# A change to a kernel

A Trainium2 kernel in raw Bass. Each change is traced through the code before it is run; then its result is given, and at the end why.

## The inputs

From the reference program:

~~~python
kernel_name = 'mk_audio_tower_d1_tok_audfeat512_r4_056e57'
~~~

The reference program's inputs, by name, type and shape:

~~~text
x: float32 [64, 64, 7]
L0_tok_W: float32 [128, 4680]
L0_tok_b: float32 [128]
L0_attn_w_qkv: float32 [1536, 128]
L0_attn_u_qkv: float32 [128]
L0_attn_sigma_qkv: float32 []
L0_attn_w_out: float32 [128, 512]
L0_attn_b_out: float32 [128]
L0_attn_u_out: float32 [512]
L0_attn_sigma_out: float32 []
L0_attn_temperature: float32 []
L0_ffn_gate_w: float32 [8, 128]
L0_ffn_w1: float32 [8, 512, 128]
L0_ffn_w2: float32 [8, 128, 512]
L0_ffn_w3: float32 [8, 512, 128]
L0_ffn_sw1: float32 [512, 128]
L0_ffn_sw2: float32 [128, 512]
~~~

## The kernel

This version passes the check below. Parts that the changes do not touch are left out, as marked.

~~~python
from contextlib import ExitStack
import concourse.bass as bass
from concourse import mybir
F32 = mybir.dt.float32
F32R = mybir.dt.float32r
BF16 = mybir.dt.bfloat16
I32 = mybir.dt.int32
U32 = mybir.dt.uint32
ALU = mybir.AluOpType
ACT = mybir.ActivationFunctionType
AX = mybir.AxisListType.X
P = 128
SEQS, LEN, CHANNELS = 64, 64, 8
TILES = SEQS * LEN // P
DIM = 128
HEADS, HEAD_DIM = 8, 64
PAIRS = HEADS // 2
INNER = HEADS * HEAD_DIM
EXPERTS, HIDDEN = 8, 512
HC = HIDDEN // P
SORTED = TILES + EXPERTS - 1
ROW = DIM + 1
C2 = CHANNELS * CHANNELS
C3 = C2 * CHANNELS
LOW = 1 + CHANNELS + C2
UC = C3 // P
EPS = 1e-5
NO_TOKEN = 1 << 20
GROUP = 4
GROUPS = TILES // GROUP
FILL = SORTED // 3
SMALL_STEPS, NORM_STEPS, ROUTE_STEPS = 15, 11, 21
SQUARED_STEP = 7
def spread(ap, axis, shape):
    return ap.unsqueeze(axis).to_broadcast(shape)
def build(nc, x_next, x_prev, w_low, w_high, tok_b, wqkv_t, wqkv, u_qkv, wout_t, wout, u_out, b_out,
          scalars, gate_t, w13_t, w2_t, sw1_t, sw2_t, square, mask_c, steps, out):
    with ExitStack() as ctx:
        def sb(name, shape, dt=F32):
            return ctx.enter_context(nc.sbuf_tensor(name, shape, dt))
        def sem(name):
            return ctx.enter_context(nc.semaphore(name))
# ... lines 43 to 46 left out
        w13 = sb("w13", [P, EXPERTS, 2 * HIDDEN])
# ... lines 48 to 54 stand in the diff
                yield flat[:, at:at + size]
                at += size
        in_c = TILES * CHANNELS
        whigh_in, wqkvT_in, wqkv_sb, wlow_in = parts(
            w13[:].rearrange("p e n -> p (e n)"), UC * CHANNELS * DIM, 3 * INNER, 3 * INNER, CHANNELS * DIM)
# ... lines 60 to 67 stand in the diff
        fill = fill.rearrange("p (t r) -> p t r", r=ROW)
        t3, t4 = (t.rearrange("p (t c) -> p t c", c=CHANNELS) for t in (t3, t4))
        uq = sb("uq", [P, 1])
        woutT = sb("woutT", [P, PAIRS, DIM])
        uo = sb("uo", [P, PAIRS])
        bout = sb("bout", [P, DIM])
# ... lines 74 to 84 stand in the diff
        rev_expert = stepc[:, 0:EXPERTS]
        tile_edges = stepc[:, EXPERTS:EXPERTS + TILES]
        tile_index = stepc[:, EXPERTS + TILES:]
        v = sb("v", [P, TILES, CHANNELS])
        vh = sb("vh", [P, TILES, CHANNELS])
        levels = sb("levels", [P, TILES * (LOW + C2)])
# ... lines 91 to 98 stand in the diff
        utl = sb("utl", [P, UC, P], F32R)
        lowth = sb("lowth", [LOW, P], F32R)
        lowtl = sb("lowtl", [LOW, P], F32R)
        z = sb("z", [P, CHANNELS, DIM])
# ... lines 103 to 122 stand in the diff
        powers = sb("powers", [P, 2])
        scrap = sb("scrap", [P, 1])
        x2t = sb("x2t", [P, P])
        x2n = sb("x2n", [P, DIM])
        logits = sb("logits", [P, TILES, EXPERTS])
# ... lines 128 to 131 left out
        fac = sb("fac", [P, 8])
        def taker(*hosts):
            parts = [[t, 0] for t in hosts]
            def take(*shape):
                size = 1
                for n in shape:
                    size *= n
                for part in parts:
                    flat, at = part
                    if at + size <= flat.shape[1]:
                        part[1] = at + size
                        ap = flat[:, at:at + size]
                        names = "abcd"[:len(shape)]
                        if len(shape) == 1:
                            return ap
                        return ap.rearrange(f"p ({' '.join(names)}) -> p {' '.join(names)}",
# ... lines 148 to 161 stand in the diff
        best = sb("best", [P, 2, TILES])
        tot = late(EXPERTS, TILES)
# ... lines 164 to 168 left out
        pos_f = late(TILES)
        pos = sb("pos", [P, TILES], U32)
# ... lines 171 to 183 stand in the diff
        ids = sb("ids", [P, SORTED], U32)
        rowsT = late(2, P)
        act = late_wide(2, HIDDEN)
# ... lines 187 to 196 stand in the diff
        filled, fill_sent = sem("fill_written"), sem("fill_sent")
        consts_cast = sem("consts_cast")
# ... lines 199 to 220 stand in the diff
        rooted = [sem("ln1_rooted"), sem("ln2_rooted")]
        powers_set = sem("powers_set")
# ... lines 223 to 229 stand in the diff
        out_sent = [sem(f"out_sent{n}") for n in range(GROUPS)]
# ... lines 231 to 239 left out
        def _(sp):
# ... lines 241 to 250 left out
            sp.dma_start(woutT[:], wout_t).then_inc(ld_att, 16)
            sp.dma_start(bout[:], b_out).then_inc(ld_att, 16)
            sp.dma_start(gateT[:], gate_t).then_inc(ld_att, 16)
            sp.dma_start(wqkv_sb, wqkv).then_inc(ld_sn, 16)
            sp.dma_start(wout_sb, wout).then_inc(ld_sn, 16)
            sp.dma_start(uq[:], u_qkv).then_inc(ld_sn, 16)
# ... lines 257 to 270 stand in the diff
                sp.dma_start(x2T_dram[:, bass.ds(t * P, P)], x2t[:]).then_inc(x2T_sent, 16)
# ... lines 272 to 304 left out
        def _(pool):
# ... lines 306 to 314 stand in the diff
            def level3(s, first=False):
                if not first:
                    pool.wait_ge(u4_psum, s)
                shape = [P, 1, C2, CHANNELS]
# ... lines 319 to 374 stand in the diff
            pool.wait_ge(x2_kept, TILES)
# ... lines 376 to 391 left out
        def _(a):
            A = nc.scalar
            for c in range(UC):
                a.wait_ge(ld_sig[c], 16)
# ... lines 396 to 408 stand in the diff
                A.copy(low_tile[:], low[:, bass.ds(s, 1), :].rearrange("p o a -> p (o a)")).then_inc(low_ready, 1)
            def features_hi(s):
                a.wait_ge(u4_psum, s + 1)
                A.copy(uth[:].rearrange("p c t -> p (c t)"), B[0][:]).then_inc(u4_hi, 1)
# ... lines 413 to 419 stand in the diff
                    a.wait_ge(x2T_sent, 16 * t)
                A.copy(x2t[:], B[4][:, 0:P]).then_inc(x2T_sb, 1)
            def keep_x2(t):
# ... lines 423 to 469 stand in the diff
            with a.Fori(2, TILES - 3) as i:
                iteration(i, True, True)
# ... lines 472 to 476 left out
            def x_group_hi(g, k, first=False):
                if not first:
# ... lines 479 to 494 stand in the diff
# ... lines 495 to 527 left out
        def _(d):
# ... lines 529 to 555 left out
            for n in range(TILES // per):
                s2 = B[2 + n][:].rearrange("p (t c) -> p t c", c=C2)
                ts = slice(n * per, (n + 1) * per)
                for into in (low[:, ts, 1 + CHANNELS:LOW], g3[:, ts, :]):
# ... lines 560 to 567 stand in the diff
                return V.tensor_tensor(out_, x_, hi.bitcast(F32), ALU.subtract).then_inc(done, 1)
            for c in range(UC):
                d.wait_ge(w_hi, c + 1)
# ... lines 571 to 578 stand in the diff
# ... lines 579 to 582 left out
            d.wait_ge(norm_mm, 1)
# ... lines 584 to 604 left out
            def one(ap):
                return ap.rearrange("p o c -> p (o c)")
            def carry():
                V.tensor_copy(scrap[:], ones[:, 0:1])
            def layer_norm(n, done, t, src, dst):
# ... lines 610 to 614 left out
                V.tensor_scalar(rstd[:, n, 0:1], meanvar[:, n, 1:2], EPS, None, ALU.add).then_inc(done, 1)
                d.wait_ge(rooted[n], t + 1)
                return V.tensor_scalar(dst, src, meanvar[:, n, 0:1], rstd[:, n, 1:2], ALU.subtract, ALU.mult)
            def weigh(s, half, first=False):
# ... lines 619 to 625 stand in the diff
            def tile_h(t):
                return one(h[:, bass.ds(t, 1), :])
            def first_norm(t):
                d.wait_ge(h_psum, t + 1)
                V.tensor_tensor(tile_h(t), B[3][:, P:P + DIM], tokb[:], ALU.add).then_inc(h_read, 1)
                d.wait_ge(h_read, t + 1)
                carry()
# ... lines 633 to 646 stand in the diff
                    .then_inc(h2_done, 1)
            def second_norm(t, first=False):
                if not first:
                    d.wait_ge(x2_kept, t)
                    d.wait_ge(x2T_psum, t)
                d.wait_ge(h2_done, t + 1)
                carry()
                layer_norm(1, ln2, t, tile_h(t), x2n[:]).then_inc(x2_ready, 1)
# ... lines 655 to 692 stand in the diff
# ... lines 693 to 695 left out
            x_lo(0)
# ... lines 697 to 714 stand in the diff
                remainder(xgl[k], xg_in[:, k, :], xgh[:, k, :], xg_lo)
# ... lines 716 to 755 left out
            rstep(V.tensor_tensor(upt[:], spread(end_t, 1, se), spread(tile_index, 2, se), ALU.is_le))
# ... lines 757 to 785 stand in the diff
                d.wait_ge(rows_in[k], (j - k) * 8 + 16)
                V.tensor_copy(ids[:, bass.ds(j, 1)], rows[:, k, DIM:ROW].bitcast(U32)).then_inc(id_kept, 1)
            def gate(j, k):
                d.wait_ge(silu_done, j + 1)
                V.tensor_tensor(hid[:, k, :], act[:, k, :], B[2 + 2 * k][:], ALU.mult).then_inc(hid_done, 1)
# ... lines 791 to 808 left out
        def _(pe):
            T = nc.tensor
            def mm(out_, lhsT, rhs, start=True, stop=True):
# ... lines 812 to 817 stand in the diff
            pe.wait_ge(small, 3)
            per = 512 // C2
            for n in range(TILES // per):
                last = mm(B[2 + n][:], before, e2[:, n * per:(n + 1) * per, :].rearrange("p t c -> p (t c)"))
# ... lines 822 to 827 stand in the diff
            for c in range(PAIRS):
                last = mm(B[6][:, nq:nq + 1], woutT[:, c, :], uo[:, c:c + 1], c == 0, c == PAIRS - 1)
            last.then_inc(norm_mm, 1)
# ... lines 831 to 833 left out
            for c in range(PAIRS):
                last = mm(B[7][:, 1 + c:2 + c], wout_sb[:, col(c)], wu[:, nq:nq + 1])
# ... lines 836 to 850 stand in the diff
                    if not first:
                        pe.wait_ge(z_sb, 2 * s - 1)
                    pe.wait_ge(u4_hi, 2 * s + 2)
                    pe.wait_ge(u4_lo, 2 * s + 2)
                for n in range(lo, hi):
                    half_, c = divmod(n, UC + 1)
                    bank, cols = B[1 + half_][:], col(half_, 512)
                    if c < UC:
                        uh, ul, wh_, wl_ = uth[:, c, :], utl[:, c, :], whigh[:, 0, c, cols], whigh[:, 1, c, cols]
                    else:
                        uh, ul, wh_, wl_ = lowth[:], lowtl[:], wlow[:, 0, cols], wlow[:, 1, cols]
                    mm(bank, uh, wh_, c == 0, False)
                    mm(bank, uh, wl_, False, False)
                    last = mm(bank, ul, wh_, False, c == UC)
# ... lines 865 to 878 stand in the diff
                return mm(out_, lhs[1], rhs[0], False, True)
            def x2_columns(t):
                pe.wait_ge(x2_ready, t + 1)
                T.transpose(B[4][:, 0:P], x2n[:], ident).then_inc(x2T_psum, 1)
# ... lines 883 to 977 stand in the diff
            features(2, 1)
# ... lines 979 to 983 left out
            iteration(TILES - 1, False, False, False)
# ... lines 985 to 991 stand in the diff
                    if not first:
                        pe.wait_ge(gelu_done, g * HC + (c + 1 - HC))
# ... lines 994 to 1008 stand in the diff
            mm(B[6][:, 0:TILES * EXPERTS], below, oh[:].rearrange("p t e -> p (t e)"))
            mm(B[7][:, 0:TILES * EXPERTS], ones, oh[:].rearrange("p t e -> p (t e)")).then_inc(rank_psum, 1)
# ... lines 1011 to 1101 left out
    same = n[:, None] // LEN == n[None, :] // LEN
# ... lines 1103 to 1138 left out
~~~

## The check

Each version is built for the chip and then run in the instruction-level simulator with its race detector on. The run must end, and the outputs must be finite and agree with the reference within bounds. A version can fail by a data race, a semaphore race, a deadlock, NaN or inf, wrong values, a read of memory that it has not written, or a refusal by the build. The simulator fills memory that was never written with NaN and refuses most reads of bytes that still belong to an earlier tile. The race detector takes semaphore waits and drains, with what follows from them, as order. Queue order serves between TensorE's matmuls and transposes, except in the row-tile case below; on another engine it does not order a compute instruction's write after an earlier compute instruction's read, whatever the distance. It also counts as data races, when nothing orders them, two engines on one PSUM bank and 32-partition quadrant, reads included; two matmuls from different row tiles of one tiling mode into one bank and quadrant; and two Pool instructions in which different Q7 cores both read or both write the same 16 partitions, the cores being counted from each operand's start partition. A wait on an engine's compute instruction covers its earlier compute instructions. Most reads of SBUF or PSUM bytes last written under another tensor's name are refused, padding included.

## Change 1, to the kernel above

~~~diff
--- before.py
+++ after.py
@@ -48,7 +48,8 @@
         whigh = sb("whigh", [P, 2, UC, CHANNELS * DIM], F32R)
         wlow = sb("wlow", [LOW, 2, CHANNELS * DIM], F32R)
         tokb = sb("tokb", [P, DIM])
-        wqkvT = sb("wqkvT", [P, 2, 3 * INNER], F32R)
+        qkw = sb("qkw", [P, HEADS, DIM])
+        vow = sb("vow", [P, 2, HEADS * DIM], F32R)
         def parts(flat, *sizes):
             at = 0
             for size in sizes:
@@ -60,8 +61,8 @@
         whigh_in = whigh_in.rearrange("p (c n) -> p c n", c=UC)
         wqkv_sb = wqkv_sb.rearrange("p (c d) -> p c d", d=DIM)
         wlow_in = wlow_in[0:LOW, :]
-        e2, xn_in, xp_in, wout_sb, sw1_in, sw2_in = parts(
-            h[:].rearrange("p t d -> p (t d)"), TILES * C2, in_c, in_c, INNER, HIDDEN, HIDDEN)
+        e2, xn_in, xp_in, wout_sb, sw1_in = parts(
+            h[:].rearrange("p t d -> p (t d)"), TILES * C2, in_c, in_c, INNER, HIDDEN)
         e2 = e2.rearrange("p (t a) -> p t a", a=C2)
         xn_in, xp_in = (t.rearrange("p (t c) -> p t c", c=CHANNELS) for t in (xn_in, xp_in))
         fill, t3, t4 = parts(x2[:].rearrange("p t r -> p (t r)"), FILL * ROW, in_c, in_c)
@@ -74,11 +75,9 @@
         scal = sb("scal", [P, 3])
         gateT = sb("gateT", [P, EXPERTS])
         sw1 = sb("sw1", [P, 2, HIDDEN], F32R)
-        sw2 = sb("sw2", [P, 2, HC, DIM], F32R)
+        sw2 = sb("sw2", [P, HC, DIM])
         sq = sb("sq", [P, 5, P])
         ident, before, upto, below, ones = (sq[:, n, :] for n in range(5))
-        before_r = sb("before_r", [P, P], F32R)
-        upto_r = sb("upto_r", [P, P], F32R)
         ident_b = sb("ident_b", [P, P], BF16)
         mask = sb("mask", [P, C3], BF16)
         stepc = sb("stepc", [P, EXPERTS + TILES + SORTED])
@@ -91,8 +90,6 @@
         low = levels[:, 0:TILES * LOW].rearrange("p (t a) -> p t a", a=LOW)
         g3 = levels[:, TILES * LOW:].rearrange("p (t a) -> p t a", a=C2)
         e3 = sb("e3", [P, C3])
-        e3h = sb("e3h", [P, C3], F32R)
-        e3l = sb("e3l", [P, C3], F32R)
         g4 = sb("g4", [P, C3])
         low_tile = sb("low_tile", [P, LOW])
         uth = sb("uth", [P, UC, P], F32R)
@@ -103,20 +100,16 @@
         maskf = z[:].rearrange("p c d -> p (c d)")[:, 0:C3]
         z4 = sb("z4", [P, 4, DIM])
         z1 = sb("z1", [P, DIM])
-        z1h = sb("z1h", [P, DIM], F32R)
-        z1l = sb("z1l", [P, DIM], F32R)
         xn = sb("xn", [P, DIM])
+        xT = sb("xT", [P, P])
         xTh = sb("xTh", [P, P], F32R)
         xTl = sb("xTl", [P, P], F32R)
-        qz = sb("qz", [P, PAIRS, 2, 2, LEN])
-        kT = sb("kT", [P, PAIRS, P])
-        vv = sb("vv", [P, HEADS, HEAD_DIM + 1])
+        xqk = sb("xqk", [P, PAIRS, 2, 2, LEN])
+        xvo = sb("xvo", [P, HEADS, DIM])
         rowmax = sb("rowmax", [P, HEADS])
         prob = sb("prob", [P, HEADS, LEN])
-        rinv = sb("rinv", [P, HEADS])
+        rinv = sb("rinv", [P, 2, HEADS])
         pz = sb("pz", [P, PAIRS, 2, 2, LEN])
-        on = sb("on", [P, HEADS, HEAD_DIM])
-        oT = sb("oT", [P, PAIRS, P])
         stats = sb("stats", [P, 2, 6])
         meanvar = sb("meanvar", [P, 2, 2])
         rstd = sb("rstd", [P, 2, 2])
@@ -148,14 +141,12 @@
                                             **dict(zip(names, shape)))
                 raise AssertionError("no room")
             return take
-        def flat4(t):
-            return t[:].rearrange("p a b c d -> p (a b c d)")
         tail = sb("tail", [P, 2 * HIDDEN])[:]
-        late = taker(levels[:, EXPERTS * HC * DIM:], e3[:], g4[:], vv[:].rearrange("p a b -> p (a b)"),
-                     on[:].rearrange("p a b -> p (a b)"), oT[:].rearrange("p a b -> p (a b)"),
-                     kT[:].rearrange("p a b -> p (a b)"), prob[:].rearrange("p a b -> p (a b)"),
-                     z4[:].rearrange("p a b -> p (a b)"))
-        late_wide = taker(z[:].rearrange("p c d -> p (c d)"), flat4(qz), flat4(pz), tail)
+        late = taker(levels[:, EXPERTS * HC * DIM:], e3[:], g4[:], xvo[:].rearrange("p a b -> p (a b)"),
+                     prob[:].rearrange("p a b -> p (a b)"), z4[:].rearrange("p a b -> p (a b)"))
+        wide = (z[:].rearrange("p c d -> p (c d)"), xqk[:].rearrange("p a b c d -> p (a b c d)"),
+                pz[:].rearrange("p a b c d -> p (a b c d)"), tail)
+        late_wide = taker(*wide)
         w2 = levels[:, 0:EXPERTS * HC * DIM].rearrange("p (e c d) -> p e c d", e=EXPERTS, c=HC)
         oh = late(TILES, EXPERTS)
         pick = late(TILES, EXPERTS)
@@ -171,13 +162,10 @@
         upt = late(SORTED, EXPERTS)
         exp_f = late(SORTED)
         exp_i = sb("exp_i", [P, SORTED], I32)
-        wh = whigh[:].rearrange("p s c n -> p (s c n)")
-        half = HC * GROUP * P
-        ghh = [wh[:, (2 * k) * half:(2 * k + 1) * half].rearrange("p (c t) -> p c t", c=HC) for k in range(2)]
-        ghl = [wh[:, (2 * k + 1) * half:(2 * k + 2) * half].rearrange("p (c t) -> p c t", c=HC) for k in range(2)]
-        gelu = late_wide(2, GROUP * P)
+        gelu_take = taker(*wide)
+        gelu = [[gelu_take(GROUP * P) for c in range(HC)] for k in range(2)]
         xg_in = sb("xg_in", [P, 2, GROUP * P])
-        late_r = taker(wqkvT[:].rearrange("p s n -> p (s n)"))
+        late_r = taker(vow[:].rearrange("p s n -> p (s n)"))
         xgh = late_r(2, GROUP * P)
         xgl = [late_r(GROUP * P), uth[:].rearrange("p c t -> p (c t)")]
         rows = late(2, ROW)
@@ -187,10 +175,7 @@
         hid = late_wide(2, HIDDEN)
         hidT = late_wide(2, HC, P)
         y = late(2, DIM)
-        b56 = ctx.enter_context(nc.psum_tensor("bank56", [P, 2, 512], F32))
-        B = {n: ctx.enter_context(nc.psum_tensor(f"bank{n}", [P, 512], F32)) for n in (0, 1, 2, 3, 4, 7)}
-        B[5], B[6] = b56[:, 0, :], b56[:, 1, :]
-        heads_out = b56[:, :, 0:4 * (HEAD_DIM + 1)].rearrange("p b (h e) -> p b h e", h=4)
+        B = [ctx.enter_context(nc.psum_tensor(f"bank{n}", [P, 512], F32)) for n in range(8)]
         ld_x, ld_c, ld_sn, ld_att, ld_ffn, ld_sw = (
             sem(f"loaded_{n}") for n in ("x", "const", "norms", "attention", "experts", "shared"))
         ld_sig = [sem(f"loaded_signature{c}") for c in range(UC + 1)]
@@ -199,22 +184,21 @@
         pads_zeroed = sem("pads_zeroed")
         ids_written = sem("ids_written")
         w_hi, w_lo = sem("signature_weights_hi"), sem("signature_weights_lo")
-        q_hi, q_lo = sem("qkv_weights_hi"), sem("qkv_weights_lo")
+        ww_psum, ww_hi, ww_lo, qkw_sb = (sem("weight_products_psum"), sem("value_out_weights_hi"),
+                                         sem("value_out_weights_lo"), sem("query_key_weights"))
         sw_hi, sw_lo = sem("shared_weights_hi"), sem("shared_weights_lo")
         small, s1_psum, s2_psum = sem("small_levels"), sem("s1_psum"), sem("s2_psum")
         norm_root, norm_mm, norm_step, exp_temp = (sem("norm_root"), sem("norm_matmul"), sem("norm_step"),
                                                    sem("exp_temperature"))
-        e3_ready, e3_hi, e3_lo, low_ready = sem("e3_ready"), sem("e3_hi"), sem("e3_lo"), sem("low_ready")
+        e3_ready, low_ready = sem("e3_ready"), sem("low_ready")
         u4_psum, u4_hi, u4_lo = sem("u4_psum"), sem("u4_hi"), sem("u4_lo")
         y_psum, z_sb, tree, h_psum, h_read = sem("y_psum"), sem("z_sb"), sem("tree"), sem("h_psum"), sem("h_read")
         ln1, ln2, xn_ready, xT_psum = sem("ln1"), sem("ln2"), sem("xn_ready"), sem("xT_psum")
         xT_hi, xT_lo = sem("xT_hi"), sem("xT_lo")
-        q_psum, k_psum, v_psum = sem("q_psum"), sem("k_psum"), sem("v_psum")
-        q_sb, k_sb, v_sb = sem("q_sb"), sem("k_sb"), sem("v_sb")
+        g_psum, g_sb, vo_psum, vo_sb = sem("xqk_psum"), sem("xqk_sb"), sem("xvo_psum"), sem("xvo_sb")
         s_psum, soft, shifted, exp_done = sem("scores_psum"), sem("row_max"), sem("shifted"), sem("exp_done")
+        summed, normalised = sem("row_sums"), sem("probabilities")
         p_psum, pA_sb, pB_sb = sem("probT_psum"), sem("probT_first_seq"), sem("probT_second_seq")
-        o_psum, o_inv, on_ready, oT_psum, o_sb = (sem("o_psum"), sem("o_inverse"), sem("o_normalised"),
-                                                  sem("oT_psum"), sem("o_sb"))
         h_biased, att_psum, h2_done = sem("h_biased"), sem("attention_psum"), sem("h2_done")
         x2_ready, x2T_psum, x2T_sb, x2_kept = sem("x2_ready"), sem("x2T_psum"), sem("x2T_sb"), sem("x2_kept")
         lg_psum, lg_sb = sem("logits_psum"), sem("logits_sb")
@@ -223,7 +207,6 @@
         route, rank_psum, pos_ready, scattered = (sem("route_step"), sem("rank_psum"), sem("pos_ready"),
                                                   sem("scattered"))
         xg_hi, xg_lo, gelu_done = sem("x_group_hi"), sem("x_group_lo"), sem("gelu_done")
-        gh_hi, gh_lo = sem("gelu_hi"), sem("gelu_lo")
         up_psum, down_psum, added = sem("up_psum"), sem("down_psum"), sem("added")
         x2T_sent = sem("x2T_sent")
         xg_loaded = [sem(f"x_group_loaded{n}") for n in range(2)]
@@ -257,14 +240,14 @@
             sp.dma_start(uo[:], u_out).then_inc(ld_sn, 16)
             sp.dma_start(scal[:], scalars).then_inc(ld_sn, 16)
             sp.dma_start(sw1_in, sw1_t).then_inc(ld_sw, 16)
-            sp.dma_start(sw2_in.rearrange("p (c d) -> p c d", c=HC), sw2_t).then_inc(ld_sw, 16)
+            sp.dma_start(sw2[:], sw2_t).then_inc(ld_sw, 16)
             sp.wait_ge(filled, 1)
             for n in range(SORTED // FILL):
                 sp.dma_start(sorted_rows[n * FILL * P:(n + 1) * FILL * P, :].rearrange("(t p) r -> p t r", p=P),
                              fill).then_inc(fill_sent, 16)
             sp.wait_ge(w_lo, UC + 1)
-            sp.wait_ge(q_lo, 1)
             sp.wait_ge(norm_mm, 2)
+            sp.wait_ge(ww_psum, 4)
             sp.dma_start(w13[:], w13_t).then_inc(ld_ffn, 16)
             def spill(t):
                 sp.wait_ge(x2T_sb, t + 1)
@@ -306,9 +289,7 @@
             nc.gpsimd.memset(powers[:, 0:1], -0.5).then_inc(powers_set, 1)
             nc.gpsimd.memset(powers[:, 1:2], 0.5).then_inc(powers_set, 1)
             pool.wait_ge(powers_set, 2)
-            nc.gpsimd.memset(qz[:], 0.0).then_inc(pads_zeroed, 1)
             nc.gpsimd.memset(pz[:], 0.0).then_inc(pads_zeroed, 1)
-            nc.gpsimd.memset(vv[:, :, HEAD_DIM:], 1.0).then_inc(pads_zeroed, 1)
             nc.gpsimd.memset(fill[:, :, 0:DIM], 0.0)
             nc.gpsimd.memset(fill[:, :, DIM:ROW].bitcast(I32), NO_TOKEN).then_inc(filled, 1)
             G = nc.gpsimd
@@ -319,56 +300,41 @@
                 def by3(t):
                     return t[:].rearrange("p (o a c) -> p o a c", o=1, c=CHANNELS)
                 G.tensor_tensor(by3(e3), spread(low[:, bass.ds(s, 1), 1 + CHANNELS:LOW], 3, shape),
-                                spread(v[:, bass.ds(s, 1), :], 2, shape), ALU.mult).then_inc(e3_ready, 1)
+                                spread(v[:, bass.ds(s, 1), :], 2, shape), ALU.mult)
                 G.tensor_tensor(by3(g4), spread(g3[:, bass.ds(s, 1), :], 3, shape),
-                                spread(vh[:, bass.ds(s, 1), :], 2, shape), ALU.mult)
-            def level3_rest(s):
-                pool.wait_ge(e3_hi, s + 1)
-                G.tensor_tensor(e3l[:], e3[:], e3h[:].bitcast(F32), ALU.subtract).then_inc(e3_lo, 1)
+                                spread(vh[:, bass.ds(s, 1), :], 2, shape), ALU.mult).then_inc(e3_ready, 1)
             def add_channels(s):
                 pool.wait_ge(z_sb, 2 * s + 2)
                 G.tensor_tensor(z4[:], z[:, 0:4, :], z[:, 4:8, :], ALU.add).then_inc(tree, 1)
-                pool.wait_ge(tree, 5 * s + 1)
+                pool.wait_ge(tree, 3 * s + 1)
                 G.tensor_tensor(z4[:, 0:2, :], z4[:, 0:2, :], z4[:, 2:4, :], ALU.add).then_inc(tree, 1)
-                pool.wait_ge(tree, 5 * s + 2)
+                pool.wait_ge(tree, 3 * s + 2)
                 G.tensor_tensor(z1[:], z4[:, 0, :], z4[:, 1, :], ALU.add).then_inc(tree, 1)
-                G.tensor_tensor(z1h[:], z4[:, 0, :], z4[:, 1, :], ALU.add).then_inc(tree, 1)
-                pool.wait_ge(tree, 5 * s + 4)
-                G.tensor_tensor(z1l[:], z1[:], z1h[:].bitcast(F32), ALU.subtract).then_inc(tree, 1)
             def root(n, done, t):
                 pool.wait_ge(done, 3 * t + 3)
                 G.tensor_tensor(rstd[:, n, 1:2], rstd[:, n, 0:1], powers[:, 0:1], ALU.pow) \
                     .then_inc(rooted[n], 1)
-            def iteration(i, f, acc, prev=True):
+            def iteration(i, f, acc):
+                if acc:
+                    add_channels(i + 1)
+                    root(0, ln1, i + 1)
                 if f:
                     level3(i + 3)
-                if prev:
-                    root(1, ln2, i - 1)
-                if acc:
-                    add_channels(i + 1)
-                if f:
-                    level3_rest(i + 3)
-                if acc:
-                    root(0, ln1, i + 1)
+                root(1, ln2, i)
             pool.wait_ge(small, SMALL_STEPS)
             level3(0, True)
             pool.wait_ge(norm_step, SQUARED_STEP)
             G.tensor_tensor(fac[:, 2:4], fac[:, 2:4], powers[:, 1:2].to_broadcast([P, 2]), ALU.pow) \
                 .then_inc(norm_root, 1)
-            level3_rest(0)
             level3(1)
-            level3_rest(1)
             add_channels(0)
             root(0, ln1, 0)
             level3(2)
-            level3_rest(2)
-            iteration(0, True, True, False)
-            with pool.Fori(1, TILES - 3) as i:
+            with pool.Fori(0, TILES - 3) as i:
                 iteration(i, True, True)
             iteration(TILES - 3, False, True)
             iteration(TILES - 2, False, True)
             iteration(TILES - 1, False, False)
-            root(1, ln2, TILES - 1)
             nc.gpsimd.iota(x2[:, :, DIM:ROW].bitcast(I32), pattern=[[P, TILES], [1, 1]], base=0,
                            channel_multiplier=1).then_inc(ids_written, 1)
             pool.wait_ge(pos_ready, 1)
@@ -396,13 +362,11 @@
                 A.copy(whigh[:, 0, c, :], whigh_in[:, c, :]).then_inc(w_hi, 1)
             a.wait_ge(ld_sig[UC], 16)
             A.copy(wlow[:, 0, :], wlow_in).then_inc(w_hi, 1)
-            a.wait_ge(ld_att, 64)
-            A.copy(wqkvT[:, 0, :], wqkvT_in).then_inc(q_hi, 1)
+            a.wait_ge(ww_psum, 4)
+            for n in range(2):
+                A.copy(vow[:, 0, n * 512:(n + 1) * 512], B[5 - 5 * n][:]).then_inc(ww_hi, 1)
             a.wait_ge(ld_sn, 80)
             A.activation(fac[:, 0:1], scal[:, 2:3], ACT.Exp).then_inc(exp_temp, 1)
-            def level3_hi(s):
-                a.wait_ge(e3_ready, s + 1)
-                A.copy(e3h[:], e3[:]).then_inc(e3_hi, 1)
             def low_features(s, first=False):
                 if not first:
                     a.wait_ge(u4_psum, s)
@@ -413,7 +377,8 @@
                 A.copy(lowth[:], B[3][0:LOW, 0:P]).then_inc(u4_hi, 1)
             def x_hi(t):
                 a.wait_ge(xT_psum, t + 1)
-                A.copy(xTh[:], B[4][:, 0:P]).then_inc(xT_hi, 1)
+                A.copy(xTh[:], B[3][:, 2 * P:3 * P]).then_inc(xT_hi, 1)
+                A.copy(xT[:], B[3][:, 2 * P:3 * P]).then_inc(xT_hi, 1)
             def x2_transposed(t, first=False):
                 a.wait_ge(x2T_psum, t + 1)
                 if not first:
@@ -423,47 +388,40 @@
                 a.wait_ge(x2_ready, t + 1)
                 A.copy(x2[:, bass.ds(t, 1), 0:DIM].rearrange("p o d -> p (o d)"), x2n[:]).then_inc(x2_kept, 1)
             def iteration(i, f, acc, prev=True, second=False):
-                a.wait_ge(q_psum, i + 1)
-                for half_ in range(2):
-                    part = slice(half_ * HEAD_DIM, (half_ + 1) * HEAD_DIM)
-                    A.activation(qz[part, :, :, half_, :],
-                                 B[5][part, :].rearrange("p (c s q) -> p c s q", c=PAIRS, s=2),
-                                 ACT.Copy, scale=fac[part, 1:2]).then_inc(q_sb, 1)
-                a.wait_ge(v_psum, i + 1)
-                A.copy(vv[:, :, 0:HEAD_DIM], B[7][:].rearrange("p (h e) -> p h e", h=HEADS)).then_inc(v_sb, 1)
+                for n in range(2):
+                    a.wait_ge(g_psum, 2 * i + (n + 1))
+                    A.activation(xqk[:, 2 * n:2 * n + 2].rearrange("p c s h q -> p (c s h q)"), B[5 + n][:],
+                                 ACT.Copy, scale=fac[:, 1:2]).then_inc(g_sb, 1)
+                for n in range(2):
+                    a.wait_ge(vo_psum, 2 * i + (n + 1))
+                    A.copy(xvo[:, 4 * n:4 * n + 4, :].rearrange("p h d -> p (h d)"), B[7 - 2 * n][:]) \
+                        .then_inc(vo_sb, 1)
                 if f:
-                    level3_hi(i + 3)
                     low_features(i + 3)
+                if prev:
+                    keep_x2(i - 1)
                 a.wait_ge(shifted, i + 1)
                 A.activation(prob[:], prob[:], ACT.Exp).then_inc(exp_done, 1)
-                if prev:
-                    keep_x2(i - 1)
+                if acc:
+                    x_hi(i + 1)
                 a.wait_ge(p_psum, i + 1)
                 A.copy(pz[0:LEN, :, :, 0, :],
-                       B[5][0:LEN, :].rearrange("k (c h q) -> k c h q", c=PAIRS, h=2)).then_inc(pA_sb, 1)
+                       B[6][0:LEN, :].rearrange("k (c h q) -> k c h q", c=PAIRS, h=2)).then_inc(pA_sb, 1)
                 if prev:
                     x2_transposed(i - 1, second)
-                a.wait_ge(oT_psum, i + 1)
-                A.copy(oT[:].rearrange("p c t -> p (c t)"), B[7][:]).then_inc(o_sb, 1)
-                if acc:
-                    x_hi(i + 1)
                 if f:
                     features_hi(i + 3)
-            level3_hi(0)
             low_features(0, True)
-            level3_hi(1)
             features_hi(0)
             low_features(1)
             a.wait_ge(norm_step, NORM_STEPS)
-            a.wait_ge(pads_zeroed, 3)
+            a.wait_ge(pads_zeroed, 1)
             x_hi(0)
             features_hi(1)
-            level3_hi(2)
             low_features(2)
             features_hi(2)
             a.wait_ge(ld_sw, 32)
             A.copy(sw1[:, 0, :], sw1_in).then_inc(sw_hi, 1)
-            A.copy(sw2[:, 0, :, :].rearrange("p c d -> p (c d)"), sw2_in).then_inc(sw_hi, 1)
             a.wait_ge(fill_sent, 16 * (SORTED // FILL))
             iteration(0, True, True, False)
             iteration(1, True, True, True, True)
@@ -479,16 +437,16 @@
                     a.wait_ge(up_psum, (g - 1) * HC)
                 a.wait_ge(xg_loaded[k], (g - k) * 8 + 16)
                 A.copy(xgh[:, k, :], xg_in[:, k, :]).then_inc(xg_hi, 1)
-            def gelus(g, k):
+            def gelus(g, k, first=False):
+                if not first:
+                    a.wait_ge(down_psum, g - 1)
                 for c in range(HC):
                     a.wait_ge(up_psum, g * HC + (c + 1))
-                    if not (isinstance(g, int) and g == 0 and c < 2):
-                        a.wait_ge(gh_lo, g * HC + (c - 1))
-                    A.activation(gelu[:, c % 2, :], B[c][:], ACT.Gelu).then_inc(gelu_done, 1)
+                    A.activation(gelu[k][c], B[c][:], ACT.Gelu).then_inc(gelu_done, 1)
             x_group_hi(0, 0, True)
             x_group_hi(1, 1, True)
-            gelus(0, 0)
-            gelus(1, 1)
+            gelus(0, 0, True)
+            gelus(1, 1, True)
             x_group_hi(2, 0)
             with a.Fori(2, GROUPS - 2, 2) as g:
                 for k in range(2):
@@ -560,8 +518,6 @@
                     step(V.tensor_tensor(into, into, s2, ALU.add))
             assert n_small == SMALL_STEPS
             d.wait_ge(ld_c, 64)
-            V.tensor_copy(before_r[:], before).then_inc(consts_cast, 1)
-            V.tensor_copy(upto_r[:], upto).then_inc(consts_cast, 1)
             V.tensor_copy(ident_b[:], ident).then_inc(consts_cast, 1)
             V.tensor_copy(mask[:], maskf).then_inc(consts_cast, 1)
             def remainder(out_, x_, hi, done):
@@ -571,8 +527,14 @@
                 remainder(whigh[:, 1, c, :], whigh_in[:, c, :], whigh[:, 0, c, :], w_lo)
             d.wait_ge(w_hi, UC + 1)
             remainder(wlow[:, 1, :], wlow_in, wlow[:, 0, :], w_lo)
-            d.wait_ge(q_hi, 1)
-            remainder(wqkvT[:, 1, :], wqkvT_in, wqkvT[:, 0, :], q_lo)
+            d.wait_ge(ww_psum, 4)
+            for n in range(2):
+                V.tensor_copy(qkw[:, 4 * n:4 * n + 4, :].rearrange("p h d -> p (h d)"), B[3 + n][:]) \
+                    .then_inc(qkw_sb, 1)
+            for n in range(2):
+                d.wait_ge(ww_hi, n + 1)
+                cols = slice(n * 512, (n + 1) * 512)
+                remainder(vow[:, 1, cols], B[5 - 5 * n][:], vow[:, 0, cols], ww_lo)
             nq = 3 * INNER // P
             n_norm = 0
             def nstep(ins):
@@ -619,7 +581,7 @@
                 cs = slice(half * 4, half * 4 + 4)
                 d.wait_ge(y_psum, 2 * s + (half + 1))
                 if half == 0 and not first:
-                    d.wait_ge(tree, 5 * s - 4)
+                    d.wait_ge(tree, 3 * s - 2)
                 V.tensor_tensor(z[:, cs, :], B[1 + half][:].rearrange("p (c d) -> p c d", c=4),
                                 spread(v[:, bass.ds(s, 1), cs].rearrange("p o c -> p (o c)"), 2, [P, 4, DIM]),
                                 ALU.mult).then_inc(z_sb, 1)
@@ -633,14 +595,14 @@
                 layer_norm(0, ln1, t, tile_h(t), xn[:]).then_inc(xn_ready, 1)
                 V.tensor_tensor(tile_h(t), tile_h(t), bout[:], ALU.add).then_inc(h_biased, 1)
             def x_lo(t):
-                d.wait_ge(xT_hi, t + 1)
-                remainder(xTl[:], B[4][:, 0:P], xTh[:], xT_lo)
+                d.wait_ge(xT_hi, 2 * t + 2)
+                remainder(xTl[:], B[3][:, 2 * P:3 * P], xTh[:], xT_lo)
             def features_lo(s):
                 d.wait_ge(u4_hi, 2 * s + 2)
                 remainder(utl[:].rearrange("p c t -> p (c t)"), B[0][:], uth[:].rearrange("p c t -> p (c t)"),
                           u4_lo)
                 remainder(lowtl[:], B[3][0:LOW, 0:P], lowth[:], u4_lo)
-            def residual(t, first=False):
+            def residual(t):
                 d.wait_ge(att_psum, t + 1)
                 d.wait_ge(h_biased, t + 1)
                 V.scalar_tensor_tensor(tile_h(t), B[7][:, 0:DIM], fac[:, 6:7], tile_h(t), ALU.mult, ALU.add) \
@@ -655,38 +617,34 @@
             def keep_logits(t):
                 d.wait_ge(lg_psum, t + 1)
                 V.tensor_copy(one(logits[:, bass.ds(t, 1), :]), B[4][:, P:P + EXPERTS]).then_inc(lg_sb, 1)
-            def iteration(i, f, u, acc, prev=True, second=True):
+            def iteration(i, f, u, acc, prev=True):
                 if acc:
                     weigh(i + 1, 1)
-                if prev:
-                    residual(i - 1)
-                d.wait_ge(k_psum, i + 1)
-                V.tensor_copy(kT[:].rearrange("p c t -> p (c t)"), B[6][:]).then_inc(k_sb, 1)
-                if prev:
-                    second_norm(i - 1, second)
+                    first_norm(i + 1)
                 d.wait_ge(s_psum, i + 1)
                 sc = B[4][:].rearrange("p (c k) -> p c k", k=LEN)
                 V.tensor_reduce(rowmax[:], sc, AX, ALU.max).then_inc(soft, 1)
                 d.wait_ge(soft, i + 1)
                 V.tensor_tensor(prob[:], sc, spread(rowmax[:], 2, [P, HEADS, LEN]), ALU.subtract) \
                     .then_inc(shifted, 1)
-                if acc:
-                    first_norm(i + 1)
                 if u:
                     weigh(i + 2, 0)
+                d.wait_ge(exp_done, i + 1)
+                V.reduce_sum(rinv[:, 0, :], prob[:], axis=AX).then_inc(summed, 1)
+                d.wait_ge(summed, 2 * i + 1)
+                V.reciprocal(rinv[:, 1, :], rinv[:, 0, :]).then_inc(summed, 1)
+                d.wait_ge(summed, 2 * i + 2)
+                V.tensor_tensor(prob[:], prob[:], spread(rinv[:, 1, :], 2, [P, HEADS, LEN]), ALU.mult) \
+                    .then_inc(normalised, 1)
+                if acc:
+                    x_lo(i + 1)
                 d.wait_ge(p_psum, i + 1)
                 V.tensor_copy(pz[LEN:P, :, :, 1, :],
-                              B[5][LEN:P, :].rearrange("k (c h q) -> k c h q", c=PAIRS, h=2)).then_inc(pB_sb, 1)
-                d.wait_ge(o_psum, i + 1)
-                inv = rinv[:].rearrange("p (b h) -> p b h", b=2)
-                V.reciprocal(inv.unsqueeze(3), heads_out[:, :, :, HEAD_DIM:]).then_inc(o_inv, 1)
-                d.wait_ge(o_inv, i + 1)
-                V.tensor_tensor(on[:].rearrange("p (b h) e -> p b h e", b=2), heads_out[:, :, :, 0:HEAD_DIM],
-                                spread(inv, 3, [P, 2, 4, HEAD_DIM]), ALU.mult).then_inc(on_ready, 1)
+                              B[6][LEN:P, :].rearrange("k (c h q) -> k c h q", c=PAIRS, h=2)).then_inc(pB_sb, 1)
                 if prev:
                     keep_logits(i - 1)
-                if acc:
-                    x_lo(i + 1)
+                residual(i)
+                second_norm(i, not prev)
                 if f:
                     features_lo(i + 3)
             features_lo(0)
@@ -697,18 +655,14 @@
             features_lo(1)
             weigh(1, 0)
             features_lo(2)
-            d.wait_ge(sw_hi, 2)
+            d.wait_ge(sw_hi, 1)
             remainder(sw1[:, 1, :], sw1_in, sw1[:, 0, :], sw_lo)
-            remainder(sw2[:, 1, :, :].rearrange("p c d -> p (c d)"), sw2_in, sw2[:, 0, :, :].rearrange("p c d -> p (c d)"), sw_lo)
             iteration(0, True, True, True, False)
-            iteration(1, True, True, True, True, True)
-            with d.Fori(2, TILES - 3) as i:
-                iteration(i, True, True, True, True, False)
-            iteration(TILES - 3, False, True, True, True, False)
-            iteration(TILES - 2, False, False, True, True, False)
-            iteration(TILES - 1, False, False, False, True, False)
-            residual(TILES - 1)
-            second_norm(TILES - 1)
+            with d.Fori(1, TILES - 3) as i:
+                iteration(i, True, True, True)
+            iteration(TILES - 3, False, True, True)
+            iteration(TILES - 2, False, False, True)
+            iteration(TILES - 1, False, False, False)
             keep_logits(TILES - 1)
             def x_group_lo(g, k):
                 d.wait_ge(xg_hi, g + 1)
@@ -757,29 +711,18 @@
             rstep(V.reduce_sum(exp_f[:], upt[:], axis=AX))
             V.tensor_scalar(exp_i[:], exp_f[:], float(EXPERTS - 1), None, ALU.min).then_inc(pos_ready, 1)
             assert n_route == ROUTE_STEPS
-            def split_gelu(g, k):
-                for c in range(HC):
-                    d.wait_ge(gelu_done, g * HC + (c + 1))
-                    V.tensor_copy(ghh[k][:, c, :], gelu[:, c % 2, :]).then_inc(gh_hi, 1)
-                    d.wait_ge(gh_hi, g * HC + (c + 1))
-                    remainder(ghl[k][:, c, :], gelu[:, c % 2, :], ghh[k][:, c, :], gh_lo)
             def add_shared(g, k):
                 d.wait_ge(down_psum, g + 1)
                 hg = h[:, bass.ds(g * GROUP, GROUP), :].rearrange("p t d -> p (t d)")
                 V.tensor_tensor(hg, hg, B[4 + k][:], ALU.add).then_inc(added, 1)
-            split_gelu(0, 0)
-            split_gelu(1, 1)
             x_group_lo(2, 0)
             add_shared(0, 0)
             with d.Fori(2, GROUPS - 2, 2) as g:
                 for k in range(2):
                     x_group_lo(g + (k + 1), 1 - k)
-                    split_gelu(g + k, k)
                     add_shared(g + (k - 1), 1 - k)
             x_group_lo(GROUPS - 1, 1)
-            split_gelu(GROUPS - 2, 0)
             add_shared(GROUPS - 3, 1)
-            split_gelu(GROUPS - 1, 1)
             add_shared(GROUPS - 2, 0)
             add_shared(GROUPS - 1, 1)
             def keep_ids(j, k):
@@ -812,6 +755,8 @@
                 return T.matmul(out_, lhsT, rhs, start=start, stop=stop)
             def col(c, n=P):
                 return slice(c * n, (c + 1) * n)
+            def place(hd):
+                return hd % 2 * PAIRS + hd // 2
             pe.wait_ge(ld_c, 64)
             pe.wait_ge(small, 1)
             mm(B[1][:, 0:TILES * CHANNELS], before, v[:].rearrange("p t c -> p (t c)")).then_inc(s1_psum, 1)
@@ -822,6 +767,17 @@
             last.then_inc(s2_psum, 1)
             pe.wait_ge(ld_sn, 80)
             pe.wait_ge(ld_att, 64)
+            pe.wait_ge(small, SMALL_STEPS)
+            for n in range(2):
+                rows_ = slice(n * HEAD_DIM, (n + 1) * HEAD_DIM)
+                for c in range(PAIRS):
+                    last = mm(B[3 + n][:, col(c)], wqkv_sb[rows_, c, :], wqkv_sb[rows_, PAIRS + c, :])
+                last.then_inc(ww_psum, 1)
+            for n in range(2):
+                rows_ = slice(n * HEAD_DIM, (n + 1) * HEAD_DIM)
+                for c in range(PAIRS):
+                    last = mm(B[5 - 5 * n][:, col(c)], wqkv_sb[rows_, 2 * PAIRS + c, :], woutT[rows_, c, :])
+                last.then_inc(ww_psum, 1)
             nq = 3 * INNER // P
             for c in range(nq):
                 mm(B[6][:, c:c + 1], wqkvT_in[:, col(c)], uq[:])
@@ -836,15 +792,16 @@
             last.then_inc(norm_mm, 1)
             pe.wait_ge(norm_step, 4)
             mm(B[6][:, 32:36], ones, nrm[:]).then_inc(norm_mm, 1)
-            def features(s, part):
+            def features(s, part, read=True):
                 if part == 0:
-                    pe.wait_ge(e3_lo, s + 1)
+                    pe.wait_ge(e3_ready, s + 1)
                 for c in range(2 * part, 2 * part + 2):
                     T.matmul(B[0][:, col(c)], g4[:, col(c)], ident, is_transpose=True, start=True, stop=False)
-                    mm(B[0][:, col(c)], e3h[:, col(c)], before_r[:], False, False)
-                    mm(B[0][:, col(c)], e3l[:, col(c)], before_r[:], False, True)
+                    mm(B[0][:, col(c)], e3[:, col(c)], before, False, True)
                 if part == 1:
                     pe.wait_ge(low_ready, s + 1)
+                    if read:
+                        pe.wait_ge(xT_lo, s - 1)
                     T.transpose(B[3][0:LOW, 0:P], low_tile[:], ident).then_inc(u4_psum, 1)
             def project(s, lo, hi, first=False):
                 if lo == 0:
@@ -865,14 +822,11 @@
                     if c == UC:
                         last.then_inc(y_psum, 1)
             def accumulate(s):
-                pe.wait_ge(tree, 5 * s + 5)
-                mm(B[3][:, P:P + DIM], upto_r[:], z1h[:], True, False)
-                mm(B[3][:, P:P + DIM], upto_r[:], z1l[:], False, True).then_inc(h_psum, 1)
-            def x_columns(t, first=False):
+                pe.wait_ge(tree, 3 * s + 3)
+                mm(B[3][:, P:P + DIM], upto, z1[:]).then_inc(h_psum, 1)
+            def x_columns(t):
                 pe.wait_ge(xn_ready, t + 1)
-                if not first:
-                    pe.wait_ge(lg_sb, t - 1)
-                T.transpose(B[4][:, 0:P], xn[:], ident).then_inc(xT_psum, 1)
+                T.transpose(B[3][:, 2 * P:3 * P], xn[:], ident).then_inc(xT_psum, 1)
             def three(out_, lhs, rhs):
                 mm(out_, lhs[0], rhs[0], True, False)
                 mm(out_, lhs[0], rhs[1], False, False)
@@ -883,95 +837,79 @@
             def router(t):
                 pe.wait_ge(x2T_sb, t + 1)
                 mm(B[4][:, P:P + EXPERTS], x2t[:], gateT[:]).then_inc(lg_psum, 1)
-            def iteration(i, f, u, acc, prev=True, second=False):
+            def iteration(i, f, u, acc, prev=True):
                 x = (xTh[:], xTl[:])
-                pe.wait_ge(xT_hi, i + 1)
+                pe.wait_ge(xT_hi, 2 * i + 2)
+                if prev:
+                    pe.wait_ge(vo_sb, 2 * i)
+                for hd in range(HEADS):
+                    by_pair = B[5 + hd // 4][:].rearrange("p (c s h q) -> p c h s q", c=2, s=2, h=2)
+                    last = mm(by_pair[:, hd // 2 % 2, hd % 2, :, :], qkw[:, place(hd), :], xT[:])
+                    if hd % 4 == 3:
+                        last.then_inc(g_psum, 1)
                 pe.wait_ge(xT_lo, i + 1)
-                for c in range(PAIRS):
-                    last = three(B[5][:, col(c)], [wqkvT[:, n, col(c)] for n in range(2)], x)
-                last.then_inc(q_psum, 1)
-                for c in range(PAIRS):
-                    last = three(B[6][:, col(c)], [wqkvT[:, n, col(PAIRS + c)] for n in range(2)], x)
-                last.then_inc(k_psum, 1)
                 if prev:
                     pe.wait_ge(h2_done, i)
-                three(B[7][:], x, [wqkvT[:, n, 2 * INNER:] for n in range(2)]).then_inc(v_psum, 1)
+                three(B[7][:], x, [vow[:, n, 0:512] for n in range(2)]).then_inc(vo_psum, 1)
                 if u:
                     project(i + 2, 0, 2)
-                pe.wait_ge(q_sb, 2 * i + 2)
-                pe.wait_ge(k_sb, i + 1)
+                pe.wait_ge(g_sb, 2 * i + 1)
+                three(B[5][:], x, [vow[:, n, 512:] for n in range(2)]).then_inc(vo_psum, 1)
+                if acc:
+                    accumulate(i + 1)
+                pe.wait_ge(g_sb, 2 * i + 2)
+                if prev:
+                    pe.wait_ge(lg_sb, i - 1)
                 T.matmul(B[4][:], ident_b[:], mask[:], start=True, stop=False)
                 for c in range(PAIRS):
                     for s in range(2):
-                        last = mm(B[4][:, col(2 * c + s, LEN)], qz[:, c, s, :, :].rearrange("p h q -> p (h q)"),
-                                  kT[:, c, col(s, LEN)], False, c == PAIRS - 1 and s == 1)
+                        last = mm(B[4][:, col(2 * c + s, LEN)],
+                                  xqk[:, c, s, :, :].rearrange("p h q -> p (h q)"),
+                                  xT[:, col(s, LEN)], False, c == PAIRS - 1 and s == 1)
                 last.then_inc(s_psum, 1)
                 if u:
-                    project(i + 2, 2, 4)
-                if acc:
-                    accumulate(i + 1)
-                if u:
+                    project(i + 2, 2, 5)
                     if acc:
                         pe.wait_ge(z_sb, 2 * i + 4)
-                    project(i + 2, 4, 6)
-                pe.wait_ge(exp_done, i + 1)
+                    project(i + 2, 5, 7)
+                pe.wait_ge(normalised, i + 1)
                 for c in range(PAIRS):
-                    last = T.transpose(B[5][:, col(c)], prob[:, 2 * c:2 * c + 2, :].rearrange("p s k -> p (s k)"),
+                    last = T.transpose(B[6][:, col(c)], prob[:, 2 * c:2 * c + 2, :].rearrange("p s k -> p (s k)"),
                                        ident)
                 last.then_inc(p_psum, 1)
+                if acc:
+                    x_columns(i + 1)
                 if prev:
                     x2_columns(i - 1)
                 if u:
-                    project(i + 2, 6, 7)
-                pe.wait_ge(v_sb, i + 1)
+                    project(i + 2, 7, 8)
+                pe.wait_ge(vo_sb, 2 * i + 2)
                 pe.wait_ge(pA_sb, i + 1)
                 pe.wait_ge(pB_sb, i + 1)
-                for c in range(PAIRS):
-                    for hd in range(2):
-                        n = 2 * c + hd
-                        last = mm(heads_out[:, n // 4, n % 4, :], pz[:, c, hd, :, :].rearrange("k s q -> k (s q)"), vv[:, n, :])
-                last.then_inc(o_psum, 1)
+                for hd in range(HEADS):
+                    last = mm(B[7][:, 0:DIM], pz[:, hd // 2, hd % 2, :, :].rearrange("k s q -> k (s q)"),
+                              xvo[:, place(hd), :], hd == 0, hd == HEADS - 1)
+                last.then_inc(att_psum, 1)
                 if prev:
                     router(i - 1)
                 if u:
-                    project(i + 2, 7, 8)
+                    project(i + 2, 8, 10)
                 if f:
                     features(i + 3, 0)
-                pe.wait_ge(on_ready, i + 1)
-                for c in range(PAIRS):
-                    last = T.transpose(B[7][:, col(c)], on[:, 2 * c:2 * c + 2, :].rearrange("p s k -> p (s k)"),
-                                       ident)
-                last.then_inc(oT_psum, 1)
-                if u:
-                    project(i + 2, 8, 9)
-                pe.wait_ge(o_sb, i + 1)
-                for c in range(PAIRS):
-                    last = mm(B[7][:, 0:DIM], oT[:, c, :], woutT[:, c, :], c == 0, c == PAIRS - 1)
-                last.then_inc(att_psum, 1)
-                if u:
-                    project(i + 2, 9, 10)
-                if acc:
-                    if prev:
-                        x_columns(i + 1)
-                    else:
-                        x_columns(i + 1, True)
-                if f:
-                    pe.wait_ge(h_read, i + 2)
                     features(i + 3, 1)
-            pe.wait_ge(small, SMALL_STEPS)
-            pe.wait_ge(norm_mm, 3)
+            pe.wait_ge(consts_cast, 2)
             pe.wait_ge(norm_step, 5)
-            pe.wait_ge(consts_cast, 4)
+            pe.wait_ge(ww_lo, 2)
+            pe.wait_ge(qkw_sb, 2)
             features(0, 0)
-            features(0, 1)
+            features(0, 1, False)
             pe.wait_ge(w_lo, UC + 1)
-            pe.wait_ge(q_lo, 1)
             project(0, 0, 10, True)
             accumulate(0)
-            pe.wait_ge(h_read, 1)
+            x_columns(0)
             features(1, 0)
-            features(1, 1)
-            x_columns(0, True)
+            pe.wait_ge(xT_lo, 1)
+            features(1, 1, False)
             pe.wait_ge(z_sb, 2)
             project(1, 0, 10)
             features(2, 0)
@@ -985,7 +923,7 @@
             pe.wait_ge(lg_sb, TILES - 1)
             x2_columns(TILES - 1)
             router(TILES - 1)
-            pe.wait_ge(sw_lo, 2)
+            pe.wait_ge(sw_lo, 1)
             def up(g, k, first=False):
                 pe.wait_ge(xg_lo, g + 1)
                 for c in range(HC):
@@ -994,15 +932,13 @@
                     three(B[c][:], [sw1[:, n, col(c)] for n in range(2)], (xgh[:, k, :], xgl[k])) \
                         .then_inc(up_psum, 1)
             def down(g, k, first=False):
-                pe.wait_ge(gh_lo, (g + 1) * HC)
+                pe.wait_ge(gelu_done, (g + 1) * HC)
                 if not first:
                     pe.wait_ge(added, g - 1)
                 for t in range(GROUP):
                     for c in range(HC):
-                        out_, gh_h, gh_l = B[4 + k][:, col(t)], ghh[k][:, c, col(t)], ghl[k][:, c, col(t)]
-                        mm(out_, gh_h, sw2[:, 0, c, :], c == 0, False)
-                        mm(out_, gh_h, sw2[:, 1, c, :], False, False)
-                        last = mm(out_, gh_l, sw2[:, 0, c, :], False, c == HC - 1)
+                        last = mm(B[4 + k][:, col(t)], gelu[k][c][:, col(t)], sw2[:, c, :],
+                                  c == 0, c == HC - 1)
                 last.then_inc(down_psum, 1)
             up(0, 0, True)
             pe.wait_ge(route, 5)
~~~

### Trace

1. Hunks in order.
- Buffers: `wqkvT` becomes `qkw` (fp32) and `vow` (F32R); `sw2` becomes plain fp32; `before_r`, `upto_r`, `e3h/l`, `z1h/l`, `kT`, `vv`, `on`, `oT` go; `xT`, `xqk`, `xvo` are new; `rinv` is [P,2,8].
- `late`, `wide`, `gelu_take`, `late_r`: new hosts; `gelu` becomes 2×4 slices.
- PSUM: eight single banks. New semaphores `ww_*`, `qkw_sb`, `g_*`, `vo_*`, `summed`, `normalised`.
- SP: `sw2` loaded directly; the `w13` load waits on `ww_psum` 4.
- Pool: one pad memset; `tree` counts 3 per tile; new order.
- ScalarE: `vow` hi from B5/B0; `x_hi` reads B3[:,256:384] twice; `xqk` from B5/B6; `xvo` from B7/B5; `pz` from B6.
- VectorE: `qkw` from B3/B4; `vow` lo; softmax normalised in place; new order.
- TensorE: weight products into B3, B4, B5, B0; new iteration.

2. Prologue weight products: do two row tiles share a bank? Rows 0:64 write B3 and B5, rows 64:128 write B4 and B0. They follow `pe.wait_ge(small, SMALL_STEPS)`, after VectorE's reads of B2..B5 (`per` = 8, four banks). The norm matmuls into B6 and B7 use other banks. ScalarE copies B5 then B0, with `ww_hi` 1 and 2; VectorE's remainder n waits `ww_hi` n+1 before touching the same bank. TensorE reuses these banks after `ww_lo` 2 and `qkw_sb` 2. Closed.

3. The `w13` overwrite of `wqkv_sb` and `wqkvT_in`: the readers are TensorE only now, covered by `norm_mm` 2 and `ww_psum` 4. The removed `q_lo` guarded a copy that is gone.

4. Space in the takers. `wide` holds four hosts of 1024 floats (`z` 8×128, `xqk` and `pz` 4×2×2×64, `tail`). The eight `gelu` slices of 512 fill them, and `act`, `hid`, `hidT` (1024 each) take `z`, `xqk`, `pz` again through `late_wide`. The expert-phase waits that separate these uses are left out. `late_r`: `vow` has 2048 floats, needing 1024 + 512. The `late` total cannot be formed, some takes being left out.

5. Counts. `tree`: three increments per tile, waits 3s+1, 3s+2, TensorE 3s+3, `weigh` 3s−2 (the first add of tile s−1, which reads `z`). `xT_hi`: two per tile, waits 2t+2. `consts_cast` 2, `pads_zeroed` 1, `sw_hi`/`sw_lo` 1 match their increments. `summed` runs 2i+1, 2i+2. `e3_ready` moved to the `g4` write, which covers the earlier `e3` write.

6. Bank B3 now has three users: [0:LOW, 0:128] low transposes, [:,128:256] `accumulate`, [:,256:384] `x_columns`. The Trainium skill, page PSUM — Partial Sum Buffer, states that two engines in one bank and quadrant collide even at disjoint columns. TensorE order in iteration i: `accumulate(i+1)`, `x_columns(i+1)`, `features(i+3,1)`.
- `accumulate(i+1)` against the B3 readers of `features(i+2)`: `project(i+2,0,2)` precedes it and waits `u4_hi`, `u4_lo` 2(i+2)+2. Readers of x(i) are covered by `xT_lo` i+1. For i = 30 (`u` false) the last features, s = 31, were waited for in iteration 29.
- `x_columns(i+1)` waits `xn_ready` i+2, after `first_norm` read B3.
- `features(s,1)` waits `xT_lo` s−1 = i+2, so `x_lo(i+1)` is done.
- ScalarE `x_hi` then VectorE `x_lo`: `d.wait_ge(xT_hi, 2 * t + 2)`.
Prologue: `features(0,1)`, `project(0)` waits, `accumulate(0)`, `x_columns(0)`, `xT_lo` 1, `features(1,1)`, `project(1)`, `features(2,1)` waiting `xT_lo` 1. Iteration 0's `project(2,0,2)` waits 6. B3 holds.

7. B5, B6, B7. Is B6 free for the `qk` matmuls of iteration i? Its readers, the `pz` copies of i−1, were waited for by `pA_sb`, `pB_sb` i in iteration i−1. They use partitions 0:64 and 64:128, different quadrants. B5: `vo_sb` 2i before `qk`, `g_sb` 2i+1 before `three(B[5]...)`. The B6 transposes follow `g_sb` 2i+2. B7: `h2_done` i before `three`, `vo_sb` 2i+2 before the attention output. All closed.

8. SBUF reuse. `xT`, `xTh` are rewritten by `x_hi(i+1)` after `xT_psum` i+2, whose transpose follows every reader in TensorE order. `xqk` and `xvo` rewrites wait on matmuls issued after their readers. `prob` subtract(i) waits `s_psum` i+1, later than the transposes of i−1. `rinv[:,0]` write(i) against `reciprocal`(i−1): `summed` 2i was waited for. `rinv[:,1]` against the multiply(i−1): `d.wait_ge(p_psum, i)` follows `normalised` i.

9. Bank B4 holds scores [0:512], the x2 transpose [0:128] and logits [128:136]. TensorE iteration i: `lg_sb` i−1, scores, `x2_columns(i-1)`, `router(i-1)`. VectorE iteration i runs `keep_logits(i - 1)`, which waits `lg_psum` i and raises `lg_sb` to i. The score matmuls of iteration i+1 carry `pe.wait_ge(lg_sb, i - 1)` with their own index, that is value i. Iteration 1: waits 0, no router yet. Iteration 2: waits 1, raised by `keep_logits(0)`, reading what `router(0)` wrote in iteration 1. Iteration 31: waits 30, `keep_logits(29)`. The count is exact. `x2_columns(i-1)` follows `normalised` i+1, after the score reads; `router` waits `x2T_sb`.

10. Cycles in iteration i. VectorE `weigh(i+1,1)` needs `project(i+1,8,10)` from TensorE i−1. `first_norm(i+1)` needs `accumulate(i+1)`, which needs Pool `add_channels(i+1)` after `z_sb` 2i+4, and TensorE needs `g_sb` 2i+1 from ScalarE; all reachable. `h2_done` i comes from VectorE i−1. `root(0)` follows. Pool `level3(i+3)` waits `u4_psum` i+3 from TensorE i−1. VectorE `second_norm(i)` waits `x2_kept` i (ScalarE `keep_x2(i-1)`, early) and `x2T_psum` i; `root(1, ln2, i)` is next on Pool. TensorE `features(i+3,1)` needs `x_lo(i+1)`, which precedes VectorE's waits on `att_psum`. ScalarE `x_hi(i+1)` waits `xT_psum` i+2, needing `normalised`, after `exp_done` earlier on ScalarE. `weigh(i+2,0)` needs B1 finished: `project(i+2,2,5)` covers n = 4, before `normalised`. It also needs `tree` 3(i+2)−2, from `add_channels(i+1)`. No cycle appears.

11. `z` and `rstd`. `weigh(i+2,1)` overwrites `z[:,4:8]` after half 0's `tree` wait. `z1` write(s) against `accumulate(s-1)`: `weigh(s,1)` for s = i+1 follows VectorE's `h_psum` wait for tile i. B2 is rewritten after `z_sb` 2i+4; B1 after `z_sb` 2s−1.

12. Shared expert. `gelus(g)` waits `down_psum` g−1, freeing `gelu[k]`; `down` waits `gelu_done` (g+1)·4. The first writes land in `z`, `xqk`, `pz` after `up_psum`, issued after all attention matmuls. `xgh` in `vow` is written by ScalarE after its loop, whose last `vo_psum` wait covers the readers. The slices are read under the name they were written.

13. Values. `qkw` head order: bank n holds heads 2c+n at index 4n+c, equal to `place(hd)`. The matmul with lhsT `qkw`[d,d'] = ΣWq·Wk gives `xqk` with the correct orientation for the score matmul. Layout c s h q matches the old `qz`. `vow` follows the same `place`. The scale `fac[:,1:2]` multiplies once. Whether V carried a factor folded into `fac[:,6:7]` is unchanged. The strided PSUM output is two runs of 64 inside one bank; operands are fp32 on both sides.

14. Weighing. No printed access lacks order, and counts agree on first, middle and last trips. The riskiest new access is the three-way sharing of B3, closed by `pe.wait_ge(xT_lo, s - 1)`; next is B4, closed by the `lg_sb` wait. Residual risk lies in the unseen expert-phase ordering of step 4. The version is expected to pass.

Verdict before the run: it passes the check (chance of passing: 66 in 100).

### Result

The version passed the check.

## Why change 1 passed

A near version failed with a data race:

~~~text
PsumBankConflict: PSUM bank conflict (core 0): PE WRITE(bank3) and the earlier PE WRITE(bank3) both use PSUM bank 3, partitions 0-31, and nothing orders them: the earlier instruction is PE instruction #6 and engine PE is only synchronized with PE instructions through #5. PSUM collision: two Tensor Engine matmuls from different row tiles (stationary operands at SBUF partitions 0 and 64, tiling mode 64x128) write the same PSUM bank quadrant (partitions 0-127 and 0-127) without ordering. The PE array runs different row tiles of one tiling mode concurrently; on trn2 this is NRT error 1004 (PSUM_COLLISION) at 4 or more fp32 columns per matmul and silently wrong sums at 1-2 columns.
[cut]
~~~

From that version to this one (the hunks that bear on the fault; 9 others are left out):

~~~diff
--- before.py
+++ after.py
@@ -756,4 +756,6 @@
             def col(c, n=P):
                 return slice(c * n, (c + 1) * n)
+            def place(hd):
+                return hd % 2 * PAIRS + hd // 2
             pe.wait_ge(ld_c, 64)
             pe.wait_ge(small, 1)
@@ -768,12 +770,12 @@
             pe.wait_ge(small, SMALL_STEPS)
             for n in range(2):
-                for hd in range(4 * n, 4 * n + 4):
-                    rows_ = slice(hd % 2 * HEAD_DIM, (hd % 2 + 1) * HEAD_DIM)
-                    last = mm(B[3 + n][:, col(hd % 4)], wqkv_sb[rows_, hd // 2, :], wqkv_sb[rows_, PAIRS + hd // 2, :])
+                rows_ = slice(n * HEAD_DIM, (n + 1) * HEAD_DIM)
+                for c in range(PAIRS):
+                    last = mm(B[3 + n][:, col(c)], wqkv_sb[rows_, c, :], wqkv_sb[rows_, PAIRS + c, :])
                 last.then_inc(ww_psum, 1)
             for n in range(2):
-                for hd in range(4 * n, 4 * n + 4):
-                    rows_ = slice(hd % 2 * HEAD_DIM, (hd % 2 + 1) * HEAD_DIM)
-                    last = mm(B[5 - 5 * n][:, col(hd % 4)], wqkv_sb[rows_, 2 * PAIRS + hd // 2, :], woutT[rows_, hd // 2, :])
+                rows_ = slice(n * HEAD_DIM, (n + 1) * HEAD_DIM)
+                for c in range(PAIRS):
+                    last = mm(B[5 - 5 * n][:, col(c)], wqkv_sb[rows_, 2 * PAIRS + c, :], woutT[rows_, c, :])
                 last.then_inc(ww_psum, 1)
             nq = 3 * INNER // P
@@ -841,5 +845,5 @@
                 for hd in range(HEADS):
                     by_pair = B[5 + hd // 4][:].rearrange("p (c s h q) -> p c h s q", c=2, s=2, h=2)
-                    last = mm(by_pair[:, hd // 2 % 2, hd % 2, :, :], qkw[:, hd, :], xT[:])
+                    last = mm(by_pair[:, hd // 2 % 2, hd % 2, :, :], qkw[:, place(hd), :], xT[:])
                     if hd % 4 == 3:
                         last.then_inc(g_psum, 1)
@@ -885,5 +889,5 @@
                 for hd in range(HEADS):
                     last = mm(B[7][:, 0:DIM], pz[:, hd // 2, hd % 2, :, :].rearrange("k s q -> k (s q)"),
-                              xvo[:, hd, :], hd == 0, hd == HEADS - 1)
+                              xvo[:, place(hd), :], hd == 0, hd == HEADS - 1)
                 last.then_inc(att_psum, 1)
                 if prev:
~~~

The easiest place to break was the new weight-product matmuls, whose stationary operands are 64-row slices of `wqkv_sb` starting at partition 0 or 64, hence two row tiles. The deciding rule is in the check's rules and the near version's message: two row tiles of one tiling mode writing one bank and quadrant need an order that the TensorE queue does not give. The Trainium skill, page PSUM — Partial Sum Buffer, states the same for the chip.

The near version chose rows by `hd % 2` and the bank by `n`. Heads 0 to 3 all wrote `B[3]`, alternating between partitions 0 and 64. The message names exactly that: two writes of bank3, "stationary operands at SBUF partitions 0 and 64", likely the matmuls of heads 0 and 1.

This version sets `rows_ = slice(n * HEAD_DIM, (n + 1) * HEAD_DIM)` once per bank. Rows 0:64 write `B[3]` and `B[5]`; rows 64:128 write `B[4]` and `B[0]`, so no bank takes two row tiles. Head 2c+n then sits at index 4n+c, which `place(hd)` = `hd % 2 * PAIRS + hd // 2` undoes where `qkw` and `xvo` are read. The pass is a simulator result; a chip run is not run.

The trace in hindsight. The forecast was right. Step 2 decided it: it asked whether two row tiles share a bank and mapped rows 0:64 to B3 and B5, rows 64:128 to B4 and B0. Step 13 confirmed index 4n+c against `place(hd)`. Step 14 ranked the sharing of B3 as riskiest, while the near run failed on the access of step 2. Steps 2, 3, 4, 6 and 12 rested partly on left-out lines: the small-level steps, some norm matmuls, VectorE's prologue, the `late` takes and the expert phase. The pass settles, for the simulator, step 4's doubts: the `late` takes fit, and reuse of the `wide` hosts by `gelu` and `late_wide` raised no race.

To carry over. When a change adds back-to-back matmuls whose operands are 64-row slices starting at partitions 0 and 64, list the PSUM bank and quadrant that each row tile writes and check that no bank and quadrant takes both in one tiling mode without a wait or an explicit drain. If the heads are regrouped by row tile, check that every later reader uses the permuted index.
